# Rebalancing of work between VectorE and GpSimd, with a new home for the short-term sum

A Trainium2 kernel in raw Bass, reviewed for correctness before it was run.

## The reference

~~~python
import numpy as np
import jax
import jax.numpy as jnp
def _softmax(x, axis=-1):
    return jax.nn.softmax(x, axis=axis)
def _gelu(x):
    return jax.nn.gelu(x, approximate=True)
def _silu(x):
    return jax.nn.silu(x)
def _sigmoid(x):
    return jax.nn.sigmoid(x)
def _layernorm(x, axis=-1, eps=1e-05):
    m = jnp.mean(x, axis=axis, keepdims=True)
    v = jnp.var(x, axis=axis, keepdims=True)
    return (x - m) / jnp.sqrt(v + eps)
def _scatter_add(tgt, idx, src, axis=0):
    return tgt.at[idx].add(src)
def _segment_sum(src, seg, n):
    return jax.ops.segment_sum(src, seg, n)
kernel_name = 'mk_rec_standalone_d1_rec_r8_1f0f46'
def setup_inputs(seed: int=0):
    np.random.seed(seed)
    _w = jnp.asarray
    def _rec_inputs():
        import jax
        import jax.numpy as jnp
        _rk = jax.random.key(seed)
        r_hist_items = -0.000161372 + 0.999968 * jax.random.normal(jax.random.fold_in(_rk, 1), (512, 200, 128), jnp.float32)
        r_hist_mask = jax.random.bernoulli(jax.random.fold_in(_rk, 2), 0.5013, (512, 200))
        r_hist_age_hours = jax.random.uniform(jax.random.fold_in(_rk, 3), (512, 200), jnp.float32, 0.0, 168)
        r_hist_popularity = jax.random.uniform(jax.random.fold_in(_rk, 4), (512, 200), jnp.float32, 0.0, 0.999999)
        return (r_hist_items, r_hist_mask, r_hist_age_hours, r_hist_popularity)
    r_hist_items, r_hist_mask, r_hist_age_hours, r_hist_popularity = _rec_inputs()
    def _L0_rec_setup():
        import jax, jax.numpy as jnp
        import numpy as np
        B, T, D = (512, 200, 128)
        K_SHORT = 5
        key = jax.random.key(seed)
        ks = jax.random.split(key, 8)
        hist_items = jax.random.normal(ks[0], (B, T, D), dtype=jnp.float32)
        hist_mask = jax.random.randint(ks[1], (B, T), 0, 2).astype(bool)
        hist_mask = hist_mask.at[:, 0].set(True)
        hist_age_hours = jax.random.uniform(ks[2], (B, T), dtype=jnp.float32) * 168.0
        hist_popularity = jax.random.uniform(ks[3], (B, T), dtype=jnp.float32)
        s = 1.0 / float(np.sqrt(D))
        Wq = jax.random.normal(ks[4], (D, D), dtype=jnp.float32) * s
        Wk = jax.random.normal(ks[5], (D, D), dtype=jnp.float32) * s
        Wv = jax.random.normal(ks[6], (D, D), dtype=jnp.float32) * s
        gate_w = jax.random.normal(ks[7], (1, 2), dtype=jnp.float32) * 0.5
        gate_b = jnp.zeros((1,), dtype=jnp.float32)
        ln_gamma = jnp.ones((D,), dtype=jnp.float32)
        ln_beta = jnp.zeros((D,), dtype=jnp.float32)
        decay_alpha = jnp.asarray(0.05, dtype=jnp.float32)
        return {'hist_items': hist_items, 'hist_mask': hist_mask, 'hist_age_hours': hist_age_hours, 'hist_popularity': hist_popularity, 'Wq': Wq, 'Wk': Wk, 'Wv': Wv, 'gate_w': gate_w, 'gate_b': gate_b, 'ln_gamma': ln_gamma, 'ln_beta': ln_beta, 'decay_alpha': decay_alpha}
    _L0_rec_all = _L0_rec_setup()
    _L0_rec_in = {k: v for k, v in _L0_rec_all.items() if k in ('Wq', 'Wk', 'Wv', 'gate_w', 'gate_b', 'ln_gamma', 'ln_beta', 'decay_alpha')}
    del _L0_rec_all
    return {'r_hist_items': r_hist_items, 'r_hist_mask': r_hist_mask, 'r_hist_age_hours': r_hist_age_hours, 'r_hist_popularity': r_hist_popularity, 'L0_rec_Wq': _L0_rec_in['Wq'], 'L0_rec_Wk': _L0_rec_in['Wk'], 'L0_rec_Wv': _L0_rec_in['Wv'], 'L0_rec_gate_w': _L0_rec_in['gate_w'], 'L0_rec_gate_b': _L0_rec_in['gate_b'], 'L0_rec_ln_gamma': _L0_rec_in['ln_gamma'], 'L0_rec_ln_beta': _L0_rec_in['ln_beta'], 'L0_rec_decay_alpha': _L0_rec_in['decay_alpha']}
def reference(r_hist_items, r_hist_mask, r_hist_age_hours, r_hist_popularity, L0_rec_Wq, L0_rec_Wk, L0_rec_Wv, L0_rec_gate_w, L0_rec_gate_b, L0_rec_ln_gamma, L0_rec_ln_beta, L0_rec_decay_alpha):
    import jax
    import jax.numpy as jnp
    def _L0_rec_ref(hist_items, hist_mask, hist_age_hours, hist_popularity, Wq, Wk, Wv, gate_w, gate_b, ln_gamma, ln_beta, decay_alpha):
        import jax, jax.numpy as jnp
        import numpy as np
        B, T, D = (512, 200, 128)
        K_SHORT = 5
        dt = hist_items.dtype
        maskf = hist_mask.astype(dt)
        alpha = jax.nn.softplus(decay_alpha) + 1e-06
        decay = jnp.exp(-alpha * hist_age_hours) * maskf
        mean_hist = (hist_items * maskf[..., None]).sum(1) / (maskf.sum(1, keepdims=True) + 1e-06)
        q = mean_hist @ Wq.T
        k = jnp.einsum('btd,ed->bte', hist_items, Wk)
        v = jnp.einsum('btd,ed->bte', hist_items, Wv)
        scale = 1.0 / float(np.sqrt(hist_items.shape[-1]))
        scores = jnp.einsum('bd,btd->bt', q, k) * scale + jnp.log(decay + 1e-12)
        scores = jnp.where(hist_mask, scores, -jnp.inf)
        attn = jax.nn.softmax(scores, axis=-1)
        long_term = jnp.einsum('bt,btd->bd', attn, v)
        cnt = jnp.maximum(hist_mask.sum(1), 1)
        K = min(K_SHORT, hist_items.shape[1])
        ar = jnp.arange(hist_items.shape[1])[None, :]
        lastk = (ar >= cnt[:, None] - K) & (ar < cnt[:, None])
        lk = lastk.astype(dt)
        denom = jnp.maximum(lk.sum(1, keepdims=True), 1.0)
        short_term = (hist_items * lk[..., None]).sum(1) / denom
        mean_pop = (hist_popularity * lk).sum(1) / denom[:, 0]
        mean_rec = (hist_age_hours * lk).sum(1) / denom[:, 0]
        ctx = jnp.stack([mean_pop, mean_rec], axis=-1)
        g = jax.nn.sigmoid(ctx @ gate_w.T + gate_b)
        user = g * short_term + (1.0 - g) * long_term
        mu = user.mean(-1, keepdims=True)
        var = user.var(-1, keepdims=True)
        return (user - mu) / jnp.sqrt(var + 1e-05) * ln_gamma + ln_beta
    y = _L0_rec_ref(r_hist_items, r_hist_mask, r_hist_age_hours, r_hist_popularity, L0_rec_Wq, L0_rec_Wk, L0_rec_Wv, L0_rec_gate_w, L0_rec_gate_b, L0_rec_ln_gamma, L0_rec_ln_beta, L0_rec_decay_alpha)
    return y
_drawn_inputs = setup_inputs
def setup_inputs(seed=0):
    import zlib
    import numpy as np
    out = dict(_drawn_inputs(seed))
    spreads = {'L0_rec_ln_gamma': (1.0, 0.2), 'L0_rec_ln_beta': (0.0, 0.1)}
    factors = {'r_hist_popularity': 64.0, 'L0_rec_gate_w': 8.0}
    for name, (base, spread) in spreads.items():
        noise = np.random.default_rng([zlib.crc32(name.encode()), seed]).standard_normal(out[name].shape)
        drawn = base * np.exp(spread * noise) if base else spread * noise
        out[name] = jnp.asarray(drawn.astype(out[name].dtype))
    for name, factor in factors.items():
        out[name] = (out[name] * factor).astype(out[name].dtype)
    return out
~~~

## The kernel before

This version passed the check below.

~~~python
import concourse.bass as bass
from concourse import mybir
from concourse.alu_op_type import AluOpType as ALU
from contextlib import ExitStack
F32 = mybir.dt.float32
U8 = mybir.dt.uint8
I32 = mybir.dt.int32
U32 = mybir.dt.uint32
ACT = mybir.ActivationFunctionType
AX = mybir.AxisListType
NUSER, NITEM, D = 512, 200, 128
P = 128
LAST = 5
PU = 8
ROWS = NITEM // PU
TU = P // PU
NTILE = NUSER // TU
PAIR = 2
NPAIR = NTILE // PAIR
GP = 4
NGROUP = NPAIR // GP
SLOTS = GP * PAIR
PROWS = PAIR * ROWS
CG = 4
PUSERS = PAIR * TU
NPROD = (ROWS + 1) // 2
CUT_SUMS, CUT_MEAN = 4, 8
MEAN_AT = 2 * D
KEPT_AT = 9
BIG, FLOOR, TINY = 3.0e38, -1.0e38, 1e-12
Q32 = 32
SCALE = float(D) ** -0.5
DOTS = 18
GPROD = ROWS - DOTS
GCHUNKS = ((0, 4), (4, GPROD))
POOL_IDENT = 5
POOL_IOTA = 7
POOL_CONSTANTS = 15
def build(nc, items, mask, age, pop, Wq, Wk, Wv, gate_w, gate_b, gamma, beta, decay_alpha, out):
    items_t = items.rearrange("u t d -> (u t d)").rearrange("(g p n) -> g p n", p=P, n=ROWS * D)
    items_rows = items.rearrange("u t d -> (u t) d")
    mask_t = mask.rearrange("u t -> (u t)").rearrange("(g p r) -> p g r", p=P, r=ROWS)
    age_t = age.rearrange("u t -> (u t)").rearrange("(g p r) -> p g r", p=P, r=ROWS)
    mask_n = mask.rearrange("(q u) t -> u q t", u=P)
    age_rows, pop_rows = (a.rearrange("u (t o) -> (u t) o", o=1) for a in (age, pop))
    ctx = ExitStack()
    with ctx:
        def sb(name, shape, dt=F32):
            return ctx.enter_context(nc.sbuf_tensor(name, shape, dt))
        def bank(name):
            return ctx.enter_context(nc.psum_tensor(name, [P, 512], F32))
        def sem(name):
            return ctx.enter_context(nc.semaphore(name))
        x = sb("x", [P, SLOTS, ROWS * D])
        wq, wk, wv = sb("wq", [P, D]), sb("wk", [P, D]), sb("wv", [P, D])
        wqk, wv_t = sb("wqk", [P, D]), sb("wv_t", [P, D])
        ident = sb("ident", [P, P])
        ones = sb("ones", [P, 1])
        own = sb("own", [P, TU])
        fold = sb("fold", [P, 2, TU])
        own_rows = sb("own_rows", [P, CG * 2, TU])
        gam, bet = sb("gam", [P, D]), sb("bet", [P, D])
        gw, gb, da = sb("gw", [P, 2]), sb("gb", [P, 1]), sb("da", [P, 1])
        mask_p = sb("mask_p", [P, NTILE, ROWS], U8)
        mask_f = sb("mask_f", [P, NTILE, ROWS])
        mask_u = sb("mask_u", [P, NGROUP, NITEM], U8)
        age_p = sb("age_p", [P, NTILE * ROWS])
        decay = sb("decay", [P, NTILE * ROWS])
        hide = sb("hide", [P, NTILE * ROWS])
        pop_taken, age_taken = sb("pop_taken", [P, NGROUP, LAST]), sb("age_taken", [P, NGROUP, LAST])
        pos = sb("pos", [P, NGROUP, LAST])
        valid = sb("valid", [P, NGROUP, LAST])
        pop_valid, age_valid = sb("pop_valid", [P, NGROUP, LAST]), sb("age_valid", [P, NGROUP, LAST])
        cnt_p = sb("cnt_p", [P, NTILE])
        st = sb("st", [P, 16, NGROUP])
        soft = sb("soft", [P, 8])
        stay_ = sb("stay", [P, NGROUP])
        junk_v = sb("junk_v", [P, PAIR, DOTS, D])
        first_row = sb("first_row", [P, NGROUP], U32)
        user0 = sb("user0", [P, NGROUP])
        group_row = sb("group_row", [P, 1], U32)
        taken = sb("taken", [P, LAST, D])
        lw = sb("lw", [P, NGROUP, LAST])
        short = sb("short", [P, D])
        mblk = sb("mblk", [P, 2, PAIR, ROWS, TU])
        pblk = sb("pblk", [P, 2, PAIR, ROWS, TU])
        sums = sb("sums", [P, PAIR, 2 * D])
        cnt_rows = sb("cnt_rows", [P, NTILE])
        rcnt_rows = sb("rcnt_rows", [P, NTILE])
        mean_p = sb("mean_p", [P, PAIR, TU, PU])
        query = sb("query", [P, 2, PAIR, D])
        gprod = sb("gprod", [P, PAIR, GPROD * D])
        score = sb("score", [P, 2, PAIR, ROWS])
        kept = sb("kept", [P, PAIR, ROWS + 1])
        pmax, pmax_t = sb("pmax", [P, Q32]), sb("pmax_t", [P, Q32])
        numax = sb("numax", [P, Q32 // PU])
        nmax_p = sb("nmax_p", [P, Q32])
        ex = sb("ex", [P, PAIR, ROWS])
        wsum = sb("wsum", [P, GP * PAIR])
        wsum_blk = sb("wsum_blk", [P, GP * PAIR, TU])
        wx = sb("wx", [P, PAIR, 2 * D])
        rden, long_scale = sb("rden", [P, 1]), sb("long_scale", [P, 1])
        att_t = sb("att_t", [P, P])
        user = sb("user", [P, D])
        bn = sb("bn", [P, 6])
        mv = sb("mv", [P, 2])
        vare, half, rstd = sb("vare", [P, 1]), sb("half", [P, 1]), sb("rstd", [P, 1])
        centred = sb("centred", [P, D])
        y = sb("y", [P, NGROUP, D])
        ps_sum = bank("ps_sum0"), bank("ps_sum1")
        ps_query = bank("ps_query0"), bank("ps_query1")
        ps_wx = bank("ps_wx0"), bank("ps_wx1")
        ps_group = bank("ps_group")
        ps_fin = bank("ps_fin")
        c_mean = tuple(b[:, MEAN_AT:MEAN_AT + TU] for b in ps_sum)
        c_query = tuple(b[:, 0:D] for b in ps_query)
        x_loaded = [sem(f"x_loaded{i}") for i in range(SLOTS)]
        ld_weights, ld_mask_p = sem("ld_weights"), sem("ld_mask_p")
        ld_mask_u, ld_age_p, ld_small = sem("ld_mask_u"), sem("ld_age_p"), sem("ld_small")
        last_gathered = sem("last_gathered")
        pool_setup, dve_setup, act_setup = sem("pool_setup"), sem("dve_setup"), sem("act_setup")
        wqk_done, wqk_ready = sem("wqk_done"), sem("wqk_ready")
        sp_exp_in, sp_exp, sp_ln_in, sp_ln, alpha_ready, decay_exp = (
            sem("sp_exp_in"), sem("sp_exp"), sem("sp_ln_in"), sem("sp_ln"), sem("alpha_ready"), sem("decay_exp"))
        decay_floored, decay_ln = sem("decay_floored"), sem("decay_ln")
        gate_in, gate_exp, rows_ready = sem("gate_in"), sem("gate_exp"), sem("rows_ready")
        short_part = sem("short_part")
        row_copied, gathered = sem("row_copied"), sem("gathered")
        mask_ready = sem("mask_ready")
        mblk_ready = sem("mblk_ready")
        sum_done, sum_copied = sem("sum_done"), sem("sum_copied")
        cnt_ready, cnt_spread, rcnt_rows_ready = sem("cnt_ready"), sem("cnt_spread"), sem("rcnt_rows_ready")
        mean_done, mean_copied = sem("mean_done"), sem("mean_copied")
        query_done, query_ready = sem("query_done"), sem("query_ready")
        gprod_ready = sem("gprod_ready")
        dots_done, gsums_done = sem("dots_done"), sem("gsums_done")
        kept_ready, pmax_ready, pmax_turned = sem("kept_ready"), sem("pmax_ready"), sem("pmax_turned")
        numax_ready, nmax_ready = sem("numax_ready"), sem("nmax_ready")
        exp_done, pblk_ready = sem("exp_done"), sem("pblk_ready")
        wx_done, wx_copied, wx_folded = sem("wx_done"), sem("wx_copied"), sem("wx_folded")
        wsum_ready, den_done, rden_ready, scale_ready = (
            sem("wsum_ready"), sem("den_done"), sem("rden_ready"), sem("scale_ready"))
        att_t_ready, long_done = sem("att_t_ready"), sem("long_done")
        user_ready, bn_ready, mv_ready, var_ready = sem("user_ready"), sem("bn_ready"), sem("mv_ready"), sem("var_ready")
        rstd_ready, centred_ready, y_ready = sem("rstd_ready"), sem("centred_ready"), sem("y_ready")
        pool_passed, dve_passed = sem("pool_passed"), sem("dve_passed")
        y_stored = sem("y_stored")
        block = ctx.enter_context(nc.Block())
        def steps(eng, step, last_step, first=0, groups=NGROUP):
            for k in range(first, GP):
                step(0, k)
            with eng.Fori(1, groups) as g:
                for k in range(GP):
                    step(g, k)
            for s in range(groups * GP, last_step + 1):
                step(s // GP, s % GP)
        def has(s, back, n=NPAIR):
            return not isinstance(s, int) or 0 <= s - back < n
        def rows(i, a, b):
            return x[:, i, a * D:b * D].rearrange("p (r d) -> p r d", d=D)
        @block.sync
        def _(sp):
            def store(q):
                sp.wait_ge(y_ready, q + 1)
                sp.dma_start(out[bass.ds(q * P, P), :], y[:, bass.ds(q, 1), :].rearrange("p q d -> p (q d)")
                             ).then_inc(y_stored, 16)
            def load(s, k, t):
                i = k * PAIR + t
                sp.dma_start(x[:, i, :], items_t[bass.ds(s * PAIR + t, 1), :, :].rearrange("g p n -> (g p) n")
                             ).then_inc(x_loaded[i], 16)
            def step(g, k):
                s = g * GP + k
                for t in range(PAIR):
                    if has(s, GP):
                        sp.wait_ge(wx_done, (s - GP) * PAIR + t + 1)
                    load(s, k, t)
            sp.dma_start(mask_p[:, :, :], mask_t).then_inc(ld_mask_p, 16)
            for dst, src in ((wq, Wq), (wk, Wk), (wv, Wv)):
                sp.dma_start(dst[:, :], src).then_inc(ld_weights, 16)
            sp.dma_start(mask_u[:, :, :], mask_n).then_inc(ld_mask_u, 16)
            load(0, 0, 0)
            sp.dma_start(gw[:, :], gate_w.broadcast_to([P, 2])).then_inc(ld_small, 16)
            for dst, src in ((da, decay_alpha), (gb, gate_b), (gam, gamma), (bet, beta)):
                sp.dma_start(dst[:, :], src.unsqueeze(0).broadcast_to([P, src.shape[0]])).then_inc(ld_small, 16)
            load(0, 0, 1)
            sp.dma_start(age_p[:, :].rearrange("p (g r) -> p g r", r=ROWS), age_t).then_inc(ld_age_p, 16)
            load(1, 1, 0)
            sp.wait_ge(last_gathered, 2 * NGROUP * 16)
            load(1, 1, 1)
            steps(sp, step, NPAIR - 1, first=2)
            for q in range(NGROUP):
                store(q)
            sp.wait_ge(y_stored, 16 * NGROUP)
        @block.gpsimd
        def _(pool):
            made = [0]
            def link(ins):
                made[0] += 1
                ins.then_inc(pool_setup, 1)
                pool.wait_ge(pool_setup, made[0])
            def select(ap, op, pattern, base, mult, fill):
                link(nc.gpsimd.affine_select(out=ap, in_=ap, compare_op=op, fill=fill, base=base,
                                             pattern=pattern, channel_multiplier=mult))
            def build_mblk(s, k):
                for t in range(PAIR):
                    if has(s, 2):
                        pool.wait_ge(sum_done, (s - 2) * PAIR + t + 1)
                    m = mask_f[:, bass.ds(s * PAIR + t, 1), :].rearrange("p g r -> p (g r)")
                    nc.gpsimd.tensor_tensor(mblk[:, k % 2, t, :, :], own[:, :].unsqueeze(1).broadcast_to([P, ROWS, TU]),
                                            m.unsqueeze(2).broadcast_to([P, ROWS, TU]), ALU.mult).then_inc(mblk_ready, 1)
            def build_pblk(s, k):
                for t in range(PAIR):
                    pool.wait_ge(exp_done, s * PAIR + t + 1)
                    if has(s, 2):
                        pool.wait_ge(wx_done, (s - 2) * PAIR + t + 1)
                    nc.gpsimd.tensor_tensor(pblk[:, k % 2, t, :, :], own[:, :].unsqueeze(1).broadcast_to([P, ROWS, TU]),
                                            ex[:, t, :].unsqueeze(2).broadcast_to([P, ROWS, TU]), ALU.mult
                                            ).then_inc(pblk_ready, 1)
            def products(s, k, t):
                pool.wait_ge(query_ready, s * PAIR + t + 1)
                if has(s, 1):
                    pool.wait_ge(gsums_done, (s - 1) * PAIR + t + 1)
                r0 = DOTS
                for a, b in GCHUNKS:
                    nc.gpsimd.tensor_tensor(gprod[:, t, a * D:b * D].rearrange("p (r d) -> p r d", d=D),
                                            rows((k % GP) * PAIR + t, r0 + a, r0 + b),
                                            query[:, k % 2, t, :].unsqueeze(1).broadcast_to([P, b - a, D]),
                                            ALU.mult).then_inc(gprod_ready, 1)
            def inverse_deviation(q):
                pool.wait_ge(var_ready, q + 1)
                nc.gpsimd.tensor_tensor(rstd[:, :], vare[:, :], half[:, :], ALU.pow).then_inc(rstd_ready, 1)
            link(nc.gpsimd.memset(own[:, :], 1.0))
            select(own[:, :], ALU.is_ge, [[-PU, TU]], 0, 1, 0.0)
            select(own[:, :], ALU.is_ge, [[PU, TU]], PU - 1, -1, 0.0)
            link(nc.gpsimd.memset(ident[:, :], 0.0))
            select(ident[:, :], ALU.not_equal, [[-1, P]], 0, 1, 1.0)
            link(nc.gpsimd.iota(user0[:, :], [[NITEM * P, NGROUP]], base=0, channel_multiplier=NITEM,
                                allow_small_or_imprecise_dtypes=True))
            link(nc.gpsimd.iota(pos[:, :, :], [[0, NGROUP], [1, LAST]], base=0, channel_multiplier=0,
                                allow_small_or_imprecise_dtypes=True))
            link(nc.gpsimd.tensor_copy(own_rows[:, :, :], own[:, :].unsqueeze(1).broadcast_to([P, CG * 2, TU])))
            pool.wait_ge(mask_ready, 1)
            build_mblk(0, 0)
            link(nc.gpsimd.memset(fold[:, :, :].rearrange("p a u -> p (a u)"), 0.0))
            for c in range(CG):
                select(fold[:, :, :], ALU.not_equal, [[-TU, 2], [-1, TU]], -32 * c, 1, 1.0)
            link(nc.gpsimd.memset(ones[:, :], 1.0))
            link(nc.gpsimd.memset(half[:, :], -0.5))
            def gather(g):
                if has(g, 1):
                    pool.wait_ge(short_part, g * LAST)
                nc.gpsimd.tensor_copy(group_row[:, :], first_row[:, bass.ds(g, 1)]).then_inc(row_copied, 1)
                pool.wait_ge(row_copied, g + 1)
                pool.sem_inc(pool_passed, 1)
                nc.gpsimd.indirect_dma_start(
                    out=taken[:, :, :].rearrange("p i d -> p (i d)"), out_offset=None, in_=items_rows,
                    in_offset=bass.IndirectOffsetOnAxis(ap=group_row[:, :], axis=0)).then_inc(gathered, 16)
            def step(g, k):
                s = g * GP + k
                if has(s, 1):
                    products(s - 1, k - 1, 1)
                if has(s, -1):
                    build_mblk(s + 1, k + 1)
                if has(s, 2):
                    build_pblk(s - 2, k - 2)
                if has(s, 0):
                    products(s, k, 0)
                if k == 0 and has(s, 0):
                    gather(g)
                if k == 3 and has(g, 1, NGROUP):
                    inverse_deviation(g - 1)
            pool.wait_ge(rows_ready, 1)
            for q in range(NGROUP):
                for dst, src in ((pop_taken, pop_rows), (age_taken, age_rows)):
                    nc.gpsimd.indirect_dma_start(
                        out=dst[:, q, :], out_offset=None, in_=src,
                        in_offset=bass.IndirectOffsetOnAxis(ap=first_row[:, q:q + 1], axis=0)).then_inc(last_gathered, 16)
            steps(pool, step, NPAIR + 3, groups=NGROUP - 1)
            assert made[0] == POOL_CONSTANTS
        @block.tensor
        def _(pe):
            def sum_rows(dst, blk, i, k, t, ms=range(NPROD)):
                for m in ms:
                    n = min(2, ROWS - 2 * m)
                    c = 32 * (m % CG)
                    ins = nc.tensor.matmul(dst[c:c + n * TU, 0:n * D],
                                           blk[:, k % 2, t, 2 * m:2 * m + n, :].rearrange("p r u -> p (r u)"),
                                           x[:, i + t, 2 * m * D:(2 * m + n) * D],
                                           start=(m < CG), stop=(m >= NPROD - CG))
                return ins
            def make_mean(s, t):
                pe.wait_ge(sum_copied, s * PAIR + t + 1)
                for rr in range(2):
                    ins = nc.tensor.matmul(c_mean[t], sums[:, t, rr * D:(rr + 1) * D], fold[:, rr, :],
                                           start=(rr == 0), stop=(rr == 1))
                ins.then_inc(mean_done, 1)
            def make_query(s, t):
                pe.wait_ge(mean_copied, s * PAIR + t + 1)
                if has(s, 1):
                    pe.wait_ge(dots_done, (s - 1) * PAIR + t + 1)
                nc.tensor.matmul(c_query[t], mean_p[:, t, :, :].rearrange("p u c -> p (u c)"), wqk[:, :],
                                 start=True, stop=True).then_inc(query_done, 1)
            def fold_rows(s, c, src):
                for t in range(PAIR):
                    pe.wait_ge(wx_copied, s * PAIR + t + 1)
                    for rr in range(2):
                        ins = nc.tensor.matmul(ps_group[:, c + t * TU:c + (t + 1) * TU], src[:, t, rr * D:(rr + 1) * D],
                                               fold[:, rr, :], start=(rr == 0), stop=(rr == 1))
                return ins
            def masked_sums(s, g, k, t):
                pe.wait_ge(x_loaded[k * PAIR + t], g * 16 + 16)
                pe.wait_ge(mblk_ready, s * PAIR + t + 1)
                if has(s, 1):
                    pe.wait_ge(sum_copied, (s - 1) * PAIR + t + 1)
                sum_rows(ps_sum[t], mblk, k * PAIR, k, t).then_inc(sum_done, 1)
            def weighted_sums(s, k, t, ms=range(NPROD)):
                if ms[0] == 0:
                    pe.wait_ge(pblk_ready, s * PAIR + t + 1)
                    if has(s, 1):
                        pe.wait_ge(wx_copied, (s - 1) * PAIR + t + 1)
                ins = sum_rows(ps_wx[t], pblk, (k % GP) * PAIR, k, t, ms)
                if ms[-1] == NPROD - 1:
                    ins.then_inc(wx_done, 1)
            def step(g, k):
                s = g * GP + k
                for t in range(PAIR):
                    back, u = (3, 1) if t == 0 else (2, 0)
                    if has(s, 0):
                        masked_sums(s, g, k, t)
                    if t == 1 and has(s, 3):
                        if k == 3 and has(g, 1):
                            pe.wait_ge(att_t_ready, g)
                        fold_rows(s - 3, PUSERS * ((k - 3) % GP), wx).then_inc(wx_folded, 1)
                    if has(s, back):
                        weighted_sums(s - back, k - back, u, range(CUT_SUMS))
                    if has(s, 0):
                        make_mean(s, t)
                    if has(s, back):
                        weighted_sums(s - back, k - back, u, range(CUT_SUMS, CUT_MEAN))
                    if has(s, 0):
                        make_query(s, t)
                    if has(s, back):
                        weighted_sums(s - back, k - back, u, range(CUT_MEAN, NPROD))
                    if t == 0 and k == 2 and has(g, 1, NGROUP):
                        pe.wait_ge(wsum_ready, g)
                        nc.tensor.matmul(ps_fin[:, 0:1], wsum_blk[:, :, :].rearrange("p t u -> p (t u)"), ones[:, :],
                                         start=True, stop=True).then_inc(den_done, 1)
                    if t == 0 and k == 3 and has(g, 1, NGROUP):
                        pe.wait_ge(att_t_ready, g)
                        nc.tensor.matmul(ps_fin[:, 256:384], att_t[:, :], wv_t[:, :], start=True, stop=True
                                         ).then_inc(long_done, 1)
            pe.wait_ge(ld_weights, 48)
            pe.wait_ge(pool_setup, POOL_IDENT)
            nc.tensor.matmul(ps_fin[:, 0:D], wq[:, :], wk[:, :], start=True, stop=True)
            nc.tensor.transpose(ps_fin[:, 128:256], wv[:, :], ident[:, :]).then_inc(wqk_done, 1)
            pe.wait_ge(pool_setup, POOL_CONSTANTS)
            pe.wait_ge(wqk_ready, 2)
            pe.wait_ge(cnt_ready, 1)
            nc.tensor.matmul(ps_fin[:, 0:NTILE], own_rows[:, :, :].rearrange("p c u -> p (c u)"), cnt_p[:, :],
                             start=True, stop=True).then_inc(cnt_spread, 1)
            steps(pe, step, NPAIR + 3)
        @block.scalar
        def _(act):
            def sum_products(s, k, t, a, b):
                if a == 0 and has(s, 2):
                    act.wait_ge(kept_ready, s - 1)
                act.wait_ge(gprod_ready, (s * PAIR + t) * len(GCHUNKS) + (1 if b <= GCHUNKS[0][1] else 2))
                for r in range(a, b):
                    src = gprod[:, t, r * D:(r + 1) * D]
                    ins = nc.scalar.activation(src, src, ACT.Copy,
                                               accum_out=score[:, k % 2, t, DOTS + r:DOTS + r + 1])
                if b == GPROD:
                    ins.then_inc(gsums_done, 1)
            def copy_sums(s, t):
                act.wait_ge(sum_done, s * PAIR + t + 1)
                if has(s, 1):
                    act.wait_ge(mean_done, (s - 1) * PAIR + t + 1)
                nc.scalar.activation(sums[:, t, :], ps_sum[t][:, 0:2 * D], ACT.Copy,
                                     scale=rcnt_rows[:, bass.ds(s * PAIR + t, 1)]).then_inc(sum_copied, 1)
            def copy_weighted(s, t):
                if t == 0 and has(s, 1):
                    act.wait_ge(wx_folded, s)
                act.wait_ge(wx_done, s * PAIR + t + 1)
                nc.scalar.activation(wx[:, t, :], ps_wx[t][:, 0:2 * D], ACT.Copy).then_inc(wx_copied, 1)
            def copy_mean(s, t):
                act.wait_ge(mean_done, s * PAIR + t + 1)
                nc.scalar.activation(mean_p[:, t, :, :], c_mean[t].unsqueeze(2).broadcast_to([P, TU, PU]), ACT.Copy
                                     ).then_inc(mean_copied, 1)
            def copy_query(s, k, t):
                act.wait_ge(query_done, s * PAIR + t + 1)
                if has(s, 2):
                    act.wait_ge(gprod_ready, ((s - 2) * PAIR + t + 1) * len(GCHUNKS))
                nc.scalar.activation(query[:, k % 2, t, :], c_query[t], ACT.Copy).then_inc(query_ready, 1)
            def exponentials(s, k):
                act.wait_ge(nmax_ready, s + 1)
                if has(s, 1):
                    act.wait_ge(pblk_ready, s * PAIR)
                for t in range(PAIR):
                    i = (k % GP) * PAIR + t
                    nc.scalar.activation(ex[:, t, :], kept[:, t, 0:ROWS], ACT.Exp, bias=nmax_p[:, t:t + 1],
                                         accum_out=wsum[:, i:i + 1]).then_inc(exp_done, 1)
            def step(g, k):
                s = g * GP + k
                if has(s, 0):
                    copy_sums(s, 0)
                if has(s, 1):
                    sum_products(s - 1, k - 1, 1, 0, 2)
                if has(s, 0):
                    copy_mean(s, 0)
                if has(s, 2):
                    if k == 2 and has(g, 1, NGROUP):
                        act.wait_ge(wsum_ready, g)
                    exponentials(s - 2, k - 2)
                if has(s, 1):
                    sum_products(s - 1, k - 1, 1, 2, GCHUNKS[0][1])
                if has(s, 0):
                    copy_query(s, k, 0)
                if has(s, 1):
                    sum_products(s - 1, k - 1, 1, GCHUNKS[0][1], GPROD)
                if has(s, 3):
                    copy_weighted(s - 3, 1)
                if has(s, 0):
                    copy_sums(s, 1)
                    sum_products(s, k, 0, 0, 2)
                    copy_mean(s, 1)
                    sum_products(s, k, 0, 2, GCHUNKS[0][1])
                    copy_query(s, k, 1)
                    sum_products(s, k, 0, GCHUNKS[0][1], GPROD)
                if has(s, 2):
                    copy_weighted(s - 2, 0)
            nc.scalar.preload_act_table_set("natural_log_exp_and_others")
            act.wait_ge(sp_exp_in, 1)
            nc.scalar.activation(soft[:, 1:2], soft[:, 0:1], ACT.Exp).then_inc(sp_exp, 1)
            act.wait_ge(sp_ln_in, 1)
            nc.scalar.activation(soft[:, 3:4], soft[:, 2:3], ACT.Ln).then_inc(sp_ln, 1)
            act.wait_ge(rcnt_rows_ready, 1)
            step(0, 0)
            act.wait_ge(alpha_ready, 1)
            act.wait_ge(ld_age_p, 16)
            nc.scalar.activation(decay[:, :], age_p[:, :], ACT.Exp, scale=soft[:, 5:6]).then_inc(decay_exp, 1)
            act.wait_ge(decay_floored, 1)
            nc.scalar.activation(decay[:, :], decay[:, :], ACT.Ln).then_inc(decay_ln, 1)
            step(0, 1)
            act.wait_ge(gate_in, 1)
            nc.scalar.activation(st[:, 12:14, :], st[:, 10:12, :], ACT.Exp).then_inc(gate_exp, 1)
            steps(act, step, NPAIR + 2, first=2)
        @block.vector
        def _(dve):
            made = [0]
            def link(ins):
                made[0] += 1
                ins.then_inc(dve_setup, 1)
                dve.wait_ge(dve_setup, made[0])
            V = nc.vector
            CNT, LOW, FIRST, DEN, RDEN, SPOP, SAGE, T0, T1, Z, ZNEG, ZABS, EZNEG, EZABS, GATE, GDIV = (
                st[:, n, :] for n in range(16))
            def setup_early():
                dve.wait_ge(ld_mask_p, 16)
                V.tensor_copy(mask_f[:, :, :], mask_p[:, :, :]).then_inc(mask_ready, 1)
                V.tensor_reduce(cnt_p[:, :], mask_p[:, :, :], AX.X, ALU.add).then_inc(cnt_ready, 1)
                dve.wait_ge(ld_mask_u, 16)
                link(V.tensor_reduce(CNT, mask_u[:, :, :], AX.X, ALU.add))
                link(V.tensor_scalar(CNT, CNT, 1.0, None, ALU.max))
                link(V.tensor_scalar(LOW, CNT, -float(LAST), None, ALU.add))
                link(V.tensor_scalar(FIRST, LOW, 0.0, None, ALU.max))
                dve.wait_ge(pool_setup, POOL_IOTA)
                V.tensor_tensor(first_row[:, :], FIRST, user0[:, :], ALU.add).then_inc(rows_ready, 1)
                dve.wait_ge(wqk_done, 1)
                V.tensor_scalar(wqk[:, :], ps_fin[:, 0:D], SCALE, None, ALU.mult).then_inc(wqk_ready, 1)
                V.tensor_copy(wv_t[:, :], ps_fin[:, 128:256]).then_inc(wqk_ready, 1)
                dve.wait_ge(cnt_spread, 1)
                link(V.tensor_scalar(cnt_rows[:, :], ps_fin[:, 0:NTILE], 1e-6, None, ALU.add))
                V.reciprocal(rcnt_rows[:, :], cnt_rows[:, :]).then_inc(rcnt_rows_ready, 1)
            def setup_decay():
                dve.wait_ge(ld_small, 80)
                V.scalar_tensor_tensor(out=soft[:, 0:1], in0=da[:, :], scalar=-1.0, in1=da[:, :],
                                       op0=ALU.mult, op1=ALU.min).then_inc(sp_exp_in, 1)
                dve.wait_ge(sp_exp, 1)
                V.tensor_scalar(soft[:, 2:3], soft[:, 1:2], 1.0, None, ALU.add).then_inc(sp_ln_in, 1)
                dve.wait_ge(sp_ln, 1)
                link(V.scalar_tensor_tensor(out=soft[:, 4:5], in0=da[:, :], scalar=0.0, in1=soft[:, 3:4],
                                            op0=ALU.max, op1=ALU.add))
                V.tensor_scalar(soft[:, 5:6], soft[:, 4:5], 1e-6, -1.0, ALU.add, ALU.mult).then_inc(alpha_ready, 1)
            def setup_hide():
                dve.wait_ge(mask_ready, 1)
                mp = mask_f[:, :, :].rearrange("p g r -> p (g r)")
                link(V.tensor_scalar(hide[:, :], mp, -1.0, BIG, ALU.add, ALU.mult))
            def setup_decay_floor():
                dve.wait_ge(decay_exp, 1)
                V.tensor_scalar(decay[:, :], decay[:, :], TINY, None, ALU.add).then_inc(decay_floored, 1)
            def setup_log_decay():
                dve.wait_ge(decay_ln, 1)
                link(V.tensor_tensor(hide[:, :], hide[:, :], decay[:, :], ALU.add))
            def setup_gate():
                link(V.tensor_scalar(DEN, CNT, float(LAST), None, ALU.min))
                link(V.reciprocal(RDEN, DEN))
                link(V.tensor_tensor(pos[:, :, :], pos[:, :, :], FIRST.unsqueeze(2).broadcast_to([P, NGROUP, LAST]), ALU.add))
                link(V.tensor_tensor(valid[:, :, :], pos[:, :, :], CNT.unsqueeze(2).broadcast_to([P, NGROUP, LAST]),
                                     ALU.is_lt))
                dve.wait_ge(last_gathered, 2 * NGROUP * 16)
                for src, kept_, total in ((pop_taken, pop_valid, SPOP), (age_taken, age_valid, SAGE)):
                    link(V.tensor_tensor(kept_[:, :, :], src[:, :, :], valid[:, :, :], ALU.mult))
                    link(V.tensor_reduce(total, kept_[:, :, :], AX.X, ALU.add))
                link(V.tensor_scalar(T0, SPOP, gw[:, 0:1], None, ALU.mult))
                link(V.scalar_tensor_tensor(out=T1, in0=SAGE, scalar=gw[:, 1:2], in1=T0, op0=ALU.mult, op1=ALU.add))
                link(V.tensor_tensor(T0, T1, RDEN, ALU.mult))
                link(V.tensor_scalar(Z, T0, gb[:, 0:1], None, ALU.add))
                link(V.tensor_scalar(ZNEG, Z, 0.0, None, ALU.min))
                V.scalar_tensor_tensor(out=ZABS, in0=Z, scalar=-1.0, in1=Z, op0=ALU.mult, op1=ALU.min
                                       ).then_inc(gate_in, 1)
            def setup_last_weights():
                dve.wait_ge(gate_exp, 1)
                link(V.tensor_scalar(T0, EZABS, 1.0, None, ALU.add))
                link(V.reciprocal(T1, T0))
                link(V.tensor_tensor(GATE, EZNEG, T1, ALU.mult))
                link(V.tensor_scalar(stay_[:, :], GATE, -1.0, 1.0, ALU.mult, ALU.add))
                link(V.tensor_tensor(GDIV, GATE, RDEN, ALU.mult))
                link(V.tensor_tensor(lw[:, :, :], valid[:, :, :], GDIV.unsqueeze(2).broadcast_to([P, NGROUP, LAST]),
                                     ALU.mult))
            def short_term(g, i):
                w = lw[:, bass.ds(g, 1), i]
                if i == 0:
                    dve.wait_ge(gathered, g * 16 + 16)
                    ins = V.tensor_scalar(short[:, :], taken[:, i, :], w, None, ALU.mult)
                else:
                    dve.wait_ge(short_part, g * LAST + i)
                    ins = V.scalar_tensor_tensor(out=short[:, :], in0=taken[:, i, :], scalar=w, in1=short[:, :],
                                                 op0=ALU.mult, op1=ALU.add)
                ins.then_inc(short_part, 1)
            def mask_scores(s, k):
                dve.wait_ge(gsums_done, s * PAIR + PAIR)
                dve.wait_ge(dots_done, s * PAIR + PAIR)
                if has(s, 1):
                    dve.wait_ge(exp_done, s * PAIR)
                V.tensor_tensor(kept[:, :, 0:ROWS], score[:, k % 2, :, :],
                                hide[:, bass.ds(s * PROWS, PROWS)].rearrange("p (t r) -> p t r", t=PAIR), ALU.add).then_inc(kept_ready, 1)
            def partition_max(s):
                dve.wait_ge(kept_ready, s + 1)
                V.tensor_reduce(pmax[:, 0:PAIR], kept[:, :, :], AX.X, ALU.max
                                ).then_inc(pmax_ready, 1)
            def turn_max(s):
                dve.wait_ge(pmax_ready, s + 1)
                V.transpose(pmax_t[:, :], pmax[:, :]).then_inc(pmax_turned, 1)
            def user_max(s):
                dve.wait_ge(pmax_turned, s + 1)
                V.tensor_reduce(numax[:, :], pmax_t[:, :].rearrange("p (u c) -> p u c", c=PU), AX.X, ALU.max, negate=True
                                ).then_inc(numax_ready, 1)
            def turn_user_max(s):
                dve.wait_ge(numax_ready, s + 1)
                V.transpose(nmax_p[:, :].rearrange("p (u c) -> p u c", c=PU),
                            numax[:, :].unsqueeze(2).broadcast_to([P, Q32 // PU, PU])).then_inc(nmax_ready, 1)
            def lay_out_sums(s):
                dve.wait_ge(exp_done, (s - 1) * PAIR)
                V.tensor_tensor(wsum_blk[:, :, :], own[:, :].unsqueeze(1).broadcast_to([P, GP * PAIR, TU]),
                                wsum[:, :].unsqueeze(2).broadcast_to([P, GP * PAIR, TU]), ALU.mult
                                ).then_inc(wsum_ready, 1)
            def dots(s, k, t, a, b):
                if a == 0:
                    dve.wait_ge(query_ready, s * PAIR + t + 1)
                for r in range(a, b):
                    ins = V.scalar_tensor_tensor(out=junk_v[:, t, r, :], in0=x[:, (k % GP) * PAIR + t, r * D:(r + 1) * D],
                                                 scalar=1.0, in1=c_query[t], op0=ALU.mult, op1=ALU.mult,
                                                 accum_out=score[:, k % 2, t, r:r + 1])
                if a < b == DOTS:
                    ins.then_inc(dots_done, 1)
            def finish_scales(g):
                dve.wait_ge(den_done, g)
                V.reciprocal(rden[:, :], ps_fin[:, 0:1]).then_inc(rden_ready, 1)
                dve.wait_ge(rden_ready, g)
                V.tensor_tensor(long_scale[:, :], rden[:, :], stay_[:, bass.ds(g - 1, 1)], ALU.mult
                                ).then_inc(scale_ready, 1)
            def finish_att(g):
                dve.wait_ge(wx_folded, g * GP)
                V.tensor_copy(att_t[:, :], ps_group[:, 0:P]).then_inc(att_t_ready, 1)
            def finish_user(g):
                dve.wait_ge(long_done, g)
                dve.wait_ge(short_part, g * LAST)
                dve.wait_ge(scale_ready, g)
                V.scalar_tensor_tensor(out=user[:, :], in0=ps_fin[:, 256:384], scalar=long_scale[:, :],
                                       in1=short[:, :], op0=ALU.mult, op1=ALU.add).then_inc(user_ready, 1)
            def finish_stats(g):
                dve.wait_ge(user_ready, g)
                V.bn_stats(bn[:, :], user[:, :]).then_inc(bn_ready, 1)
            def finish_moments(g):
                dve.wait_ge(bn_ready, g)
                dve.sem_inc(dve_passed, 1)
                V.bn_aggr(mv[:, :], bn[:, :]).then_inc(mv_ready, 1)
            def finish_variance(g):
                dve.wait_ge(mv_ready, g)
                V.tensor_scalar(vare[:, :], mv[:, 1:2], 1e-5, None, ALU.add).then_inc(var_ready, 1)
            def finish_centre(g):
                dve.wait_ge(mv_ready, g)
                V.scalar_tensor_tensor(out=centred[:, :], in0=user[:, :], scalar=mv[:, 0:1], in1=gam[:, :],
                                       op0=ALU.subtract, op1=ALU.mult).then_inc(centred_ready, 1)
            def finish_scale(g):
                dve.wait_ge(rstd_ready, g)
                dve.wait_ge(centred_ready, g)
                V.scalar_tensor_tensor(out=y[:, bass.ds(g - 1, 1), :].rearrange("p q d -> p (q d)"), in0=centred[:, :],
                                       scalar=rstd[:, :], in1=bet[:, :], op0=ALU.mult, op1=ALU.add
                                       ).then_inc(y_ready, 1)
            def step(g, k):
                s = g * GP + k
                fin = has(g, 1, NGROUP)
                for i in range(DOTS):
                    if i == DOTS - 2 and k == 1 and fin:
                        lay_out_sums(s)
                    if 2 < i < 3 + LAST and k == 0 and fin and has(s, 0):
                        short_term(g - 1, i - 3)
                    if has(s, 1):
                        dots(s - 1, k - 1, 1, i, i + 1)
                if k == 1 and not fin:
                    setup_decay_floor()
                    setup_gate()
                    setup_log_decay()
                parts = {}
                if k == 3 and fin:
                    parts = dict(zip((6, 7, 8, 9, 10, 12), (
                        finish_user, finish_stats, finish_moments, finish_variance, finish_centre, finish_scale)))
                if k == 2 and fin:
                    parts = {3: finish_scales, 11: finish_att}
                for i in range(DOTS):
                    if has(s, 1):
                        if i == KEPT_AT:
                            mask_scores(s - 1, k - 1)
                        if i == KEPT_AT + 2:
                            partition_max(s - 1)
                        if i == KEPT_AT + 4:
                            turn_max(s - 1)
                        if i == KEPT_AT + 6:
                            user_max(s - 1)
                        if i == KEPT_AT + 8:
                            turn_user_max(s - 1)
                            if not has(s, 0) and fin and k == 0:
                                for j in range(LAST):
                                    short_term(g - 1, j)
                    if i in parts:
                        parts[i](g)
                    if has(s, 0):
                        dots(s, k, 0, i, i + 1)
            link(V.memset(pmax[:, :], 0.0))
            link(V.memset(kept[:, :, ROWS:ROWS + 1], FLOOR))
            setup_early()
            setup_decay()
            step(0, 0)
            setup_hide()
            step(0, 1)
            step(0, 2)
            setup_last_weights()
            steps(dve, step, NPAIR + 3, first=3)
    return nc
def kernel(**inputs):
    import numpy as _np
    import concourse.bacc as _bacc
    from concourse.bass_utils import run_bass_kernel_spmd as _run
    names = ["r_hist_items", "r_hist_mask", "r_hist_age_hours", "r_hist_popularity", "L0_rec_Wq", "L0_rec_Wk",
             "L0_rec_Wv", "L0_rec_gate_w", "L0_rec_gate_b", "L0_rec_ln_gamma", "L0_rec_ln_beta", "L0_rec_decay_alpha"]
    nc = _bacc.Bacc("TRN2", target_bir_lowering=False, num_devices=1)
    arrays, args = {}, []
    for name in names:
        a = _np.ascontiguousarray(inputs[name])
        arrays[f"in_{name}_dram"] = a
        args.append(nc.dram_tensor(f"in_{name}_dram", a.shape, mybir.dt.from_np(a.dtype), kind="ExternalInput").ap())
    out = nc.dram_tensor("out_dram", (NUSER, D), F32, kind="ExternalOutput").ap()
    build(nc, *args, out)
    r = _run(nc, [arrays], core_ids=[0])
    return r.results[0]["out_dram"]
~~~

## The change

The change takes load off VectorE, the engine that carries the dot products. Score masking (`mask_scores`) and the layout of the softmax sums (`lay_out_sums`) become GpSimd instructions, and `hide_ready` hands the finished log-decay mask to GpSimd. The short-term accumulator `short` moves from SBUF into the unused columns 384:512 of `ps_fin`, so its updates stop using a second SBUF read. TensorE gains a wait on `short_part` so that it never writes that bank while VectorE is accumulating in it.

~~~diff
--- before.py
+++ after.py
@@ -25,9 +25,9 @@
 PUSERS = PAIR * TU
 NPROD = (ROWS + 1) // 2
 CUT_SUMS, CUT_MEAN = 4, 8
 MEAN_AT = 2 * D
-KEPT_AT = 9
+MAX_AT = 9
 BIG, FLOOR, TINY = 3.0e38, -1.0e38, 1e-12
 Q32 = 32
 SCALE = float(D) ** -0.5
 DOTS = 18
@@ -80,9 +80,8 @@
         user0 = sb("user0", [P, NGROUP])
         group_row = sb("group_row", [P, 1], U32)
         taken = sb("taken", [P, LAST, D])
         lw = sb("lw", [P, NGROUP, LAST])
-        short = sb("short", [P, D])
         mblk = sb("mblk", [P, 2, PAIR, ROWS, TU])
         pblk = sb("pblk", [P, 2, PAIR, ROWS, TU])
         sums = sb("sums", [P, PAIR, 2 * D])
         cnt_rows = sb("cnt_rows", [P, NTILE])
@@ -111,8 +110,9 @@
         ps_query = bank("ps_query0"), bank("ps_query1")
         ps_wx = bank("ps_wx0"), bank("ps_wx1")
         ps_group = bank("ps_group")
         ps_fin = bank("ps_fin")
+        short = ps_fin[:, 384:512]
         c_mean = tuple(b[:, MEAN_AT:MEAN_AT + TU] for b in ps_sum)
         c_query = tuple(b[:, 0:D] for b in ps_query)
         x_loaded = [sem(f"x_loaded{i}") for i in range(SLOTS)]
         ld_weights, ld_mask_p = sem("ld_weights"), sem("ld_mask_p")
@@ -121,9 +121,9 @@
         pool_setup, dve_setup, act_setup = sem("pool_setup"), sem("dve_setup"), sem("act_setup")
         wqk_done, wqk_ready = sem("wqk_done"), sem("wqk_ready")
         sp_exp_in, sp_exp, sp_ln_in, sp_ln, alpha_ready, decay_exp = (
             sem("sp_exp_in"), sem("sp_exp"), sem("sp_ln_in"), sem("sp_ln"), sem("alpha_ready"), sem("decay_exp"))
-        decay_floored, decay_ln = sem("decay_floored"), sem("decay_ln")
+        decay_floored, decay_ln, hide_ready = sem("decay_floored"), sem("decay_ln"), sem("hide_ready")
         gate_in, gate_exp, rows_ready = sem("gate_in"), sem("gate_exp"), sem("rows_ready")
         short_part = sem("short_part")
         row_copied, gathered = sem("row_copied"), sem("gathered")
         mask_ready = sem("mask_ready")
@@ -225,8 +225,23 @@
                     nc.gpsimd.tensor_tensor(gprod[:, t, a * D:b * D].rearrange("p (r d) -> p r d", d=D),
                                             rows((k % GP) * PAIR + t, r0 + a, r0 + b),
                                             query[:, k % 2, t, :].unsqueeze(1).broadcast_to([P, b - a, D]),
                                             ALU.mult).then_inc(gprod_ready, 1)
+            def mask_scores(s, k):
+                pool.wait_ge(gsums_done, s * PAIR + PAIR)
+                pool.wait_ge(dots_done, s * PAIR + PAIR)
+                if has(s, 1):
+                    pool.wait_ge(exp_done, s * PAIR)
+                else:
+                    pool.wait_ge(hide_ready, 1)
+                nc.gpsimd.tensor_tensor(kept[:, :, 0:ROWS], score[:, k % 2, :, :],
+                                        hide[:, bass.ds(s * PROWS, PROWS)].rearrange("p (t r) -> p t r", t=PAIR),
+                                        ALU.add).then_inc(kept_ready, 1)
+            def lay_out_sums(s):
+                pool.wait_ge(exp_done, (s - 1) * PAIR)
+                nc.gpsimd.tensor_tensor(wsum_blk[:, :, :], own[:, :].unsqueeze(1).broadcast_to([P, GP * PAIR, TU]),
+                                        wsum[:, :].unsqueeze(2).broadcast_to([P, GP * PAIR, TU]), ALU.mult
+                                        ).then_inc(wsum_ready, 1)
             def inverse_deviation(q):
                 pool.wait_ge(var_ready, q + 1)
                 nc.gpsimd.tensor_tensor(rstd[:, :], vare[:, :], half[:, :], ALU.pow).then_inc(rstd_ready, 1)
             link(nc.gpsimd.memset(own[:, :], 1.0))
@@ -262,10 +277,14 @@
                 if has(s, -1):
                     build_mblk(s + 1, k + 1)
                 if has(s, 2):
                     build_pblk(s - 2, k - 2)
+                if has(s, 1):
+                    mask_scores(s - 1, k - 1)
                 if has(s, 0):
                     products(s, k, 0)
+                if k == 1 and has(g, 1, NGROUP):
+                    lay_out_sums(s)
                 if k == 0 and has(s, 0):
                     gather(g)
                 if k == 3 and has(g, 1, NGROUP):
                     inverse_deviation(g - 1)
@@ -342,8 +361,9 @@
                     if has(s, back):
                         weighted_sums(s - back, k - back, u, range(CUT_MEAN, NPROD))
                     if t == 0 and k == 2 and has(g, 1, NGROUP):
                         pe.wait_ge(wsum_ready, g)
+                        pe.wait_ge(short_part, g * LAST)
                         nc.tensor.matmul(ps_fin[:, 0:1], wsum_blk[:, :, :].rearrange("p t u -> p (t u)"), ones[:, :],
                                          start=True, stop=True).then_inc(den_done, 1)
                     if t == 0 and k == 3 and has(g, 1, NGROUP):
                         pe.wait_ge(att_t_ready, g)
@@ -489,9 +509,9 @@
                 dve.wait_ge(decay_exp, 1)
                 V.tensor_scalar(decay[:, :], decay[:, :], TINY, None, ALU.add).then_inc(decay_floored, 1)
             def setup_log_decay():
                 dve.wait_ge(decay_ln, 1)
-                link(V.tensor_tensor(hide[:, :], hide[:, :], decay[:, :], ALU.add))
+                V.tensor_tensor(hide[:, :], hide[:, :], decay[:, :], ALU.add).then_inc(hide_ready, 1)
             def setup_gate():
                 link(V.tensor_scalar(DEN, CNT, float(LAST), None, ALU.min))
                 link(V.reciprocal(RDEN, DEN))
                 link(V.tensor_tensor(pos[:, :, :], pos[:, :, :], FIRST.unsqueeze(2).broadcast_to([P, NGROUP, LAST]), ALU.add))
@@ -520,21 +540,14 @@
             def short_term(g, i):
                 w = lw[:, bass.ds(g, 1), i]
                 if i == 0:
                     dve.wait_ge(gathered, g * 16 + 16)
-                    ins = V.tensor_scalar(short[:, :], taken[:, i, :], w, None, ALU.mult)
+                    ins = V.tensor_scalar(short, taken[:, i, :], w, None, ALU.mult)
                 else:
                     dve.wait_ge(short_part, g * LAST + i)
-                    ins = V.scalar_tensor_tensor(out=short[:, :], in0=taken[:, i, :], scalar=w, in1=short[:, :],
+                    ins = V.scalar_tensor_tensor(out=short, in0=taken[:, i, :], scalar=w, in1=short,
                                                  op0=ALU.mult, op1=ALU.add)
                 ins.then_inc(short_part, 1)
-            def mask_scores(s, k):
-                dve.wait_ge(gsums_done, s * PAIR + PAIR)
-                dve.wait_ge(dots_done, s * PAIR + PAIR)
-                if has(s, 1):
-                    dve.wait_ge(exp_done, s * PAIR)
-                V.tensor_tensor(kept[:, :, 0:ROWS], score[:, k % 2, :, :],
-                                hide[:, bass.ds(s * PROWS, PROWS)].rearrange("p (t r) -> p t r", t=PAIR), ALU.add).then_inc(kept_ready, 1)
             def partition_max(s):
                 dve.wait_ge(kept_ready, s + 1)
                 V.tensor_reduce(pmax[:, 0:PAIR], kept[:, :, :], AX.X, ALU.max
                                 ).then_inc(pmax_ready, 1)
@@ -548,13 +561,8 @@
             def turn_user_max(s):
                 dve.wait_ge(numax_ready, s + 1)
                 V.transpose(nmax_p[:, :].rearrange("p (u c) -> p u c", c=PU),
                             numax[:, :].unsqueeze(2).broadcast_to([P, Q32 // PU, PU])).then_inc(nmax_ready, 1)
-            def lay_out_sums(s):
-                dve.wait_ge(exp_done, (s - 1) * PAIR)
-                V.tensor_tensor(wsum_blk[:, :, :], own[:, :].unsqueeze(1).broadcast_to([P, GP * PAIR, TU]),
-                                wsum[:, :].unsqueeze(2).broadcast_to([P, GP * PAIR, TU]), ALU.mult
-                                ).then_inc(wsum_ready, 1)
             def dots(s, k, t, a, b):
                 if a == 0:
                     dve.wait_ge(query_ready, s * PAIR + t + 1)
                 for r in range(a, b):
@@ -576,9 +584,9 @@
                 dve.wait_ge(long_done, g)
                 dve.wait_ge(short_part, g * LAST)
                 dve.wait_ge(scale_ready, g)
                 V.scalar_tensor_tensor(out=user[:, :], in0=ps_fin[:, 256:384], scalar=long_scale[:, :],
-                                       in1=short[:, :], op0=ALU.mult, op1=ALU.add).then_inc(user_ready, 1)
+                                       in1=short, op0=ALU.mult, op1=ALU.add).then_inc(user_ready, 1)
             def finish_stats(g):
                 dve.wait_ge(user_ready, g)
                 V.bn_stats(bn[:, :], user[:, :]).then_inc(bn_ready, 1)
             def finish_moments(g):
@@ -601,10 +609,8 @@
             def step(g, k):
                 s = g * GP + k
                 fin = has(g, 1, NGROUP)
                 for i in range(DOTS):
-                    if i == DOTS - 2 and k == 1 and fin:
-                        lay_out_sums(s)
                     if 2 < i < 3 + LAST and k == 0 and fin and has(s, 0):
                         short_term(g - 1, i - 3)
                     if has(s, 1):
                         dots(s - 1, k - 1, 1, i, i + 1)
@@ -619,17 +625,15 @@
                 if k == 2 and fin:
                     parts = {3: finish_scales, 11: finish_att}
                 for i in range(DOTS):
                     if has(s, 1):
-                        if i == KEPT_AT:
-                            mask_scores(s - 1, k - 1)
-                        if i == KEPT_AT + 2:
+                        if i == MAX_AT:
                             partition_max(s - 1)
-                        if i == KEPT_AT + 4:
+                        if i == MAX_AT + 2:
                             turn_max(s - 1)
-                        if i == KEPT_AT + 6:
+                        if i == MAX_AT + 4:
                             user_max(s - 1)
-                        if i == KEPT_AT + 8:
+                        if i == MAX_AT + 6:
                             turn_user_max(s - 1)
                             if not has(s, 0) and fin and k == 0:
                                 for j in range(LAST):
                                     short_term(g - 1, j)
~~~

## The check

The check is the build for the chip, then a run in the instruction-level simulator with its race detector on. The run must end, and the outputs must be finite and agree with the reference within bounds. The ways it can end:

A. it passes
B. a data race: two accesses to the same memory (SBUF, PSUM or DRAM) that nothing orders, a PSUM bank conflict among them
C. a semaphore race: a wait that different increments can meet, or an increment or clear that is not ordered with a wait and can change what the wait sees
D. deadlock or hang: instructions wait on each other for ever, whether the build finds the cycle, the simulator stops, or the run times out
E. NaN or inf turns up in an output or on the way
F. wrong values: finite, but they differ from the reference by more than the check allows
G. a read of memory that was never written or still holds another tile's data, or an access out of bounds
H. the build refuses the kernel: no space, an operand or instruction that the hardware rules do not allow, or a check of the builder such as low-precision accumulation
I. the chip stops the program with an error

## The review, before the run

Sizes: NPAIR = 16, GP = 4, NGROUP = 4. GpSimd, TensorE and VectorE run steps 0 to 19.

**Operands after the move to PSUM (highest risk).** `short = ps_fin[:, 384:512]` is now a PSUM operand, so every instruction using it needs checking.
- `short_term` with i = 0 reads `taken` from SBUF and writes fp32 PSUM. This is legal.
- `short_term` with i > 0 reads `taken` (SBUF) and `short` (PSUM). That is one PSUM tensor input, which is legal.
- `finish_user` has `in0=ps_fin[:, 256:384]` and `in1=short`. Both tensor inputs are now PSUM. Before the change, `in1` was SBUF.

The Trainium skill's PSUM page allows a VectorE instruction at most one tensor input from PSUM. Given two, the chip reads the second as zeros and reports no error. `long_scale` is a pointer scalar and does not count, but `in0` and `in1` do. On the chip, `user` would lose `g * short_term` and keep only the scaled long-term part. The layernorm would then run on the wrong vector for all 512 users. No semaphore cures this. A builder that enforces the rule refuses the instruction; a simulator that models it gives finite wrong values; if neither looks, the run passes. This line deserves the least trust.

**`ps_fin` bank ordering.** TensorE writes column 0 at k = 2 after `pe.wait_ge(short_part, g * LAST)`, so all five updates are done. It writes 256:384 at k = 3 after `att_t_ready`, which follows VectorE's read of column 0. The next group's `short_term` follows `finish_user`, which waited on `long_done`. No collision. `start=True` clears written-bits, not data, so `short` survives both matmuls.

**`kept`.** GpSimd writes it after `pool.wait_ge(exp_done, s * PAIR)`. Those exponentials followed `nmax_ready`, hence `partition_max` of the previous pair. VectorE reads after `kept_ready` s+1. The FLOOR column is not touched.

**`score`.** VectorE's `dots(s)` reuses the parity read by `mask_scores(s-2)`. VectorE saw `kept_ready` ≥ s-1 in `partition_max(s-2)` one step earlier. ScalarE has its own `act.wait_ge(kept_ready, s - 1)`. At k = 0, `(k-1) % 2` is 1, the parity of 4g-1.

**`hide`.** Only s = 0 takes the `hide_ready` branch. GpSimd's later reads follow in its program order. VectorE reaches `setup_log_decay` between its two loops of step 1, before `partition_max(0)` waits, so there is no cycle.

**`wsum` and `wsum_blk`.** `lay_out_sums` runs at s = 5, 9, 13, 17, waiting on `exp_done` ≥ 8, 16, 24, 32. That gives four increments of `wsum_ready`, matching the waits of 1 to 4. ScalarE overwrites `wsum` only after `wsum_ready` g. Overwriting `wsum_blk` is ordered after the denominator matmul through `den_done`, `finish_variance`, `var_ready` and GpSimd's `inverse_deviation`.

**Deadlock.** In GpSimd step s, `build_pblk(s-2)` needs ScalarE's `exponentials(s-2)`. These need `kept` from GpSimd step s-1. `mask_scores(s-1)` then needs `gsums_done` 2s, whose products were issued at the start of the same GpSimd step, and `dots_done` 2s from VectorE's first loop. Neither needs later GpSimd work. In the tail, `mask_scores(15)` runs at s = 16, and VectorE then issues the last five `short_term` parts before TensorE's step 18 waits for 20.

**Semaphores.** `kept_ready` and `wsum_ready` each still have one producer, now GpSimd. `hide_ready` has one increment. Dropping one `link` leaves the local VectorE count consistent.

**Layouts and numerics.** The two moved GpSimd instructions use only SBUF operands with unchanged shapes. No sum is reordered and no new uninitialised read appears.

Synchronisation closes everywhere. What remains is the pair of PSUM inputs in `finish_user`, a hardware operand rule that the build most plausibly enforces.

A 23%, B 3%, C 1%, D 2%, E 1%, F 13%, G 1%, H 55%, I 1%

Forecast: H

## The result

The version was refused by the build.

~~~text
AssertionError: scalar_tensor_tensor: in0 and in1 cannot both be in PSUM; an instruction reads at most one non-scalar input from PSUM (copy one to SBUF first)
  line 653, in _: steps(dve, step, NPAIR + 3, first=3)
  line 154, in steps: step(g, k)
  line 641, in step: parts[i](g)
  line 587, in finish_user: V.scalar_tensor_tensor(out=user[:, :], in0=ps_fin[:, 256:384], scalar=long_scale[:, :],
~~~

## The repair

A later version passed the same check. Against the failing version:

~~~diff
--- before.py
+++ after.py
@@ -81,6 +81,7 @@
         group_row = sb("group_row", [P, 1], U32)
         taken = sb("taken", [P, LAST, D])
         lw = sb("lw", [P, NGROUP, LAST])
+        short = sb("short", [P, D])
         mblk = sb("mblk", [P, 2, PAIR, ROWS, TU])
         pblk = sb("pblk", [P, 2, PAIR, ROWS, TU])
         sums = sb("sums", [P, PAIR, 2 * D])
@@ -111,7 +112,7 @@
         ps_wx = bank("ps_wx0"), bank("ps_wx1")
         ps_group = bank("ps_group")
         ps_fin = bank("ps_fin")
-        short = ps_fin[:, 384:512]
+        short_sum = ps_fin[:, 384:512]
         c_mean = tuple(b[:, MEAN_AT:MEAN_AT + TU] for b in ps_sum)
         c_query = tuple(b[:, 0:D] for b in ps_query)
         x_loaded = [sem(f"x_loaded{i}") for i in range(SLOTS)]
@@ -541,11 +542,11 @@
                 w = lw[:, bass.ds(g, 1), i]
                 if i == 0:
                     dve.wait_ge(gathered, g * 16 + 16)
-                    ins = V.tensor_scalar(short, taken[:, i, :], w, None, ALU.mult)
+                    ins = V.tensor_scalar(short_sum, taken[:, i, :], w, None, ALU.mult)
                 else:
                     dve.wait_ge(short_part, g * LAST + i)
-                    ins = V.scalar_tensor_tensor(out=short, in0=taken[:, i, :], scalar=w, in1=short,
-                                                 op0=ALU.mult, op1=ALU.add)
+                    ins = V.scalar_tensor_tensor(out=short_sum if i < LAST - 1 else short[:, :], in0=taken[:, i, :], scalar=w,
+                                                 in1=short_sum, op0=ALU.mult, op1=ALU.add)
                 ins.then_inc(short_part, 1)
             def partition_max(s):
                 dve.wait_ge(kept_ready, s + 1)
@@ -585,7 +586,7 @@
                 dve.wait_ge(short_part, g * LAST)
                 dve.wait_ge(scale_ready, g)
                 V.scalar_tensor_tensor(out=user[:, :], in0=ps_fin[:, 256:384], scalar=long_scale[:, :],
-                                       in1=short, op0=ALU.mult, op1=ALU.add).then_inc(user_ready, 1)
+                                       in1=short[:, :], op0=ALU.mult, op1=ALU.add).then_inc(user_ready, 1)
             def finish_stats(g):
                 dve.wait_ge(user_ready, g)
                 V.bn_stats(bn[:, :], user[:, :]).then_inc(bn_ready, 1)
~~~

## Which parts matter

Each of these was run through the same check:

- only the part of the repair at lines 84 to 84 (from `mblk = sb("mblk", [P, 2, PAIR, ROWS, TU])`) of the failing version: was refused by the build, as before
- only the part of the repair at lines 588 to 588 (from `in1=short, op0=ALU.mult, op1=ALU.add).then_inc(user_ready, 1)`) of the failing version: was refused by the build, as before

## Why

The fault comes from two lines taken together. The change replaces the SBUF tensor `short` with a view of a PSUM bank, `short = ps_fin[:, 384:512]`. `finish_user` already had a PSUM input, `in0=ps_fin[:, 256:384]`, and it still adds the short-term part, now as `in1=short`. Both tensor inputs of that `scalar_tensor_tensor` therefore lie in PSUM, and the builder's assertion refuses exactly this: "in0 and in1 cannot both be in PSUM".

The traceback shows how the builder reached it. VectorE calls `steps(dve, step, NPAIR + 3, first=3)`. That first emits `step(0, 3)`, where `fin = has(g, 1, NGROUP)` is false because 0 - 1 is negative, so `parts` stays empty. The next calls are in the `Fori` body, which matches the printed frame `step(g, k)`. There `g` is not an int, so `has` returns true. At k = 3, `parts` maps index 6 to `finish_user`, which is the first emission of the bad instruction.

The other uses of `short` are within the rule. `short_term` with i = 0 reads `taken` from SBUF and only writes PSUM. For i above 0 it reads `taken` from SBUF and `short` from PSUM, which is one PSUM input. The scalars `w` and `long_scale` are SBUF operands and do not count as tensor inputs.

The repair separates the two roles of the name. `short` is again an SBUF tensor, and the PSUM columns become `short_sum`. The first four parts accumulate in `short_sum`. The last part, i = 4, reads `short_sum` as its one PSUM input and writes its result to SBUF through `out=short_sum if i < LAST - 1 else short[:, :]`. `finish_user` then reads `in1=short[:, :]` from SBUF, leaving `ps_fin[:, 256:384]` as its only PSUM input. This cures the fault and does not just quiet the check: the operand really moves, with no extra instruction.

The runs of parts agree. The new `short = sb("short", [P, D])` alone was refused as before, because the later line `short = ps_fin[:, 384:512]` rebinds the name. The `in1=short[:, :]` edit alone was refused as before, because a full slice of the PSUM view is still PSUM. The decisive step is that `short` stops naming PSUM, together with a last write that fills the SBUF tensor. Without that write, `finish_user` would read SBUF that nothing had written (not run). The rename and the `short_term` edits were not run alone either.

The move of `mask_scores` and `lay_out_sums` to GpSimd, `hide_ready`, `MAX_AT` and the new `pe.wait_ge(short_part, g * LAST)` have nothing to do with the refusal. The repair leaves them as they are, and the repaired version passed. Putting `short` wholly back in SBUF should also satisfy the rule (not run). As the failing version was never simulated, its outputs are not shown.

## On a chip

The Trainium skill's PSUM page says that a VectorE instruction given two tensor inputs from PSUM reads the second as zeros on trn2 and reports no error. By the code, `user` would then lose the gated short-term part and the layernorm would run on the long-term part alone, giving finite wrong outputs. This rests on that page and the code; the refused program never ran.

## The review in hindsight

The review was right in both cause and letter. The deciding step was to follow the name `short` to every instruction that uses it after it became a view of `ps_fin`, and to count PSUM tensor inputs at each one. That cleared both forms of `short_term` and left `finish_user`, where the review wrote "Both tensor inputs are now PSUM." It also saw that the pointer scalar `long_scale` does not change the count and that no semaphore could help.

The code did not show whether the builder enforces the rule. The review said so and kept chances for F and A, which was fair on what could be read. Its forecast of H was an inference about the builder, and the assertion confirmed it. Its checks of the moved GpSimd work raised no false alarm: the repaired version keeps those lines and passed. No real flaw shows.

## What to carry to other kernels

When a buffer moves from SBUF to PSUM, list every instruction that reads it, including readers whose lines the change hardly touches, and count the tensor inputs from PSUM at each. A VectorE instruction may have one; pointer scalars do not count. If an accumulator in PSUM that VectorE updates must meet another PSUM operand, let its last update write to SBUF, as the repair does at no extra instruction. A name bound first to SBUF and then rebound to PSUM still means PSUM, and slicing it does not change that.
